# A change to a kernel

A Trainium2 kernel in Tile. Each change is traced through the code before it is run; then its result is given, and at the end why.

## The inputs

From the reference program:

~~~python
kernel_name = 'mk_gnn_ffn_d4_gnn_r8_5af5a5'
~~~

The reference program's inputs, by name, type and shape:

~~~text
x: float32 [1250, 512]
src: int32 [20000]
dst: int32 [20000]
edge_attr_4: float32 [20000, 4]
L0_gnn_W: float32 [512, 512]
L0_gnn_b: float32 [512]
L0_ffn_gate_w: float32 [8, 512]
L0_ffn_gate_b: float32 [8]
L0_ffn_w1: float32 [8, 512, 2048]
L0_ffn_b1: float32 [8, 2048]
L0_ffn_w2: float32 [8, 2048, 512]
L0_ffn_b2: float32 [8, 512]
L1_gnn_W: float32 [512, 512]
L1_gnn_W_edge: float32 [4, 512]
L1_gnn_att_src: float32 [4, 128]
L1_gnn_att_dst: float32 [4, 128]
L1_gnn_att_edge: float32 [4, 128]
L1_gnn_bias: float32 [512]
L1_gnn_gamma: float32 [512]
L1_gnn_beta: float32 [512]
L1_ffn_Wr: float32 [512, 8]
L1_ffn_br: float32 [8]
L1_ffn_W1: float32 [8, 512, 256]
L1_ffn_b1: float32 [8, 256]
L1_ffn_W2: float32 [8, 256, 512]
L1_ffn_b2: float32 [8, 512]
L2_gnn_W1: float32 [512, 1024]
L2_gnn_att_src1: float32 [4, 256]
L2_gnn_att_dst1: float32 [4, 256]
L2_gnn_b1: float32 [1024]
L2_gnn_W2: float32 [1024, 1024]
L2_gnn_att_src2: float32 [4, 256]
L2_gnn_att_dst2: float32 [4, 256]
L2_gnn_b2: float32 [1024]
L2_gnn_fcW: float32 [1024, 512]
L2_gnn_fcb: float32 [512]
L2_ffn_gfc1_w: float32 [512, 512]
L2_ffn_gfc1_b: float32 [512]
L2_ffn_gfc2_w: float32 [8, 512]
L2_ffn_gfc2_b: float32 [8]
L2_ffn_W1: float32 [256, 512]
L2_ffn_b1: float32 [256]
L2_ffn_W2: float32 [512, 256]
L2_ffn_b2: float32 [512]
L2_ffn_ln_g: float32 [512]
L2_ffn_ln_b: float32 [512]
L2_ffn_tv_W1: float32 [8, 256, 512]
L2_ffn_tv_b1: float32 [8, 256]
L2_ffn_tv_W2: float32 [8, 512, 256]
L2_ffn_tv_b2: float32 [8, 512]
L2_ffn_tv_ln_g: float32 [8, 512]
L2_ffn_tv_ln_b: float32 [8, 512]
L3_gnn_W_self: float32 [512, 512]
L3_gnn_W_neigh: float32 [512, 512]
L3_gnn_bias: float32 [512]
L3_gnn_gamma: float32 [512]
L3_gnn_beta: float32 [512]
L3_ffn_W_router: float32 [512, 32]
L3_ffn_b_router: float32 [32]
L3_ffn_W_up: float32 [8, 512, 1365]
L3_ffn_b_up: float32 [8, 1365]
L3_ffn_W_down: float32 [32, 1365, 512]
L3_ffn_b_down: float32 [32, 512]
~~~

## The kernel

This version passes the check below. Parts that the changes do not touch are left out, as marked.

~~~python
from contextlib import ExitStack
import concourse.bass as bass
import concourse.tile as tile
from concourse import mybir
from concourse._compat import with_exitstack
from concourse.masks import make_identity
F32 = mybir.dt.float32
F16 = mybir.dt.float16
BF16 = mybir.dt.bfloat16
I32 = mybir.dt.int32
U32 = mybir.dt.uint32
U16 = mybir.dt.uint16
AF = mybir.ActivationFunctionType
OP = mybir.AluOpType
AX = mybir.AxisListType
ds = bass.ds
N = 1250
E = 20000
D = 512
P = 125
NT = N // P
# ... lines 22 to 29 left out
class Net:
    def __init__(self, ctx, tc, a):
        self.ctx, self.tc, self.nc, self.a = ctx, tc, tc.nc, a
        nc = self.nc
        self.psum = ctx.enter_context(tc.tile_pool(name="psum", bufs=8, space=bass.MemoryType.PSUM))
        self.wst = ctx.enter_context(tc.tile_pool(name="wst", bufs=4))
# ... lines 36 to 39 left out
        self.iota = c.tile([128, N], F16, name="iota")
        nc.gpsimd.iota(self.iota, pattern=[[1, N]], base=0, channel_multiplier=0,
# ... lines 42 to 47 left out
        self.X = c.tile([P, NT, D], F32, name="X")
        self.CT = c.tile([P, NT, N], U16, name="CT")
# ... lines 50 to 52 left out
        self.wa = [c.tile([128, kt, 8], F32, name=f"wa{j}") for j, kt in ((1, 4), (2, 8))]
        self.mbd = tc.dram_tile([N, N], BF16, name="mbd")
    def pool(self, ctx, name, bufs=1):
        return ctx.enter_context(self.tc.tile_pool(name=name, bufs=bufs))
    def bank(self, name):
        return self.psum.tile([128, 512], F32, name=name, tag="b")
    def weights(self, src, p, n, name):
        w = self.wst.tile([128, 2048], F32, name=name, tag="w")
        dst = w[:p, :n]
        if len(src.shape) == 3:
            dst = dst.rearrange("p (k n) -> p k n", k=src.shape[1])
        self.nc.sync.dma_start(dst, src)
        return dst
# ... lines 66 to 69 left out
    def copy(self, out, in_):
        self.flip ^= 1
        if self.flip:
            self.nc.scalar.copy(out, in_)
        else:
            self.nc.vector.tensor_copy(out, in_)
    def rsqrt(self, pool, out, v, name):
# ... lines 77 to 80 left out
        nc.vector.reciprocal(out, s)
# ... lines 82 to 85 left out
    def layernorm(self, pool, out, x, name):
# ... lines 87 to 94 left out
        r = pool.tile([P, NT], F32, name=name + "_r")
# ... lines 96 to 99 left out
        for i in range(NT):
            if i % 2:
                nc.scalar.activation(out[:, i, :], x[:, i, :], AF.Identity,
                                     bias=nmr[:, i:i + 1], scale=r[:, i:i + 1])
# ... lines 104 to 106 left out
    def transposed(self, out, x, k0=0, kn=4):
        for c0, cn in CHUNKS:
            for k in range(kn):
                ps = self.bank("xt_ps")
                for i in range(cn // P):
                    self.nc.tensor.transpose(ps[:, i * P:(i + 1) * P],
                                             x[:, c0 // P + i, k * 128:(k + 1) * 128], self.ident[:P, :P])
                self.copy(out[:, k0 + k, c0:c0 + cn], ps[:, :cn])
    def normed(self, ctx, name, transposed=True):
        pool = self.pool(ctx, name)
        XN = pool.tile([P, NT, D], F32, name=name + "_xn")
        self.layernorm(pool, XN, self.X, name)
        XNT = None
        if transposed:
            XNT = pool.tile([128, 4, N], F32, name=name + "_xnt")
            self.transposed(XNT, XN)
        return XN, XNT
    def prelude(self):
        nc, tc, a = self.nc, self.tc, self.a
        X, ES, SI = self.X, self.ES, self.SI
        with ExitStack() as ctx:
# ... lines 128 to 134 left out
            nc.gpsimd.dma_start(X, a["x"].rearrange("(t p) d -> p t d", p=P))
# ... lines 136 to 153 left out
            nc.vector.tensor_reduce(blk, ge[:, 1:NT, :].rearrange("p b j -> p j b"), AX.X, OP.add)
# ... lines 155 to 179 left out
            add = p.tile([P, NT], F32, name="add")
            nc.vector.scalar_tensor_tensor(add, start[:P, :], float(GS), ps[:P, 0:NT], OP.mult, OP.add)
            nc.vector.tensor_scalar(add, add, -1.0, None, OP.add)
            nc.vector.tensor_tensor(scan, scan, add[:, :, None].to_broadcast([P, NT, EJ]), OP.add)
            nc.vector.tensor_tensor(scan, scan, oh, OP.mult)
            pos = p.tile([P, EJ], F32, name="pos")
            nc.vector.tensor_reduce(pos, scan.rearrange("p b j -> p j b"), AX.X, OP.add)
# ... lines 187 to 211 left out
        with ExitStack() as ctx:
            p = self.pool(ctx, "cnt")
            q = self.pool(ctx, "cnt2", bufs=6)
            C = p.tile([P, NT, N], F32, name="C")
# ... lines 216 to 218 left out
            cols = [(0, 512), (512, 512), (1024, N - 1024)]
            for g in range(NG):
                b = nc.vector.value_load(self.bgrp[0:1, g:g + 1], min_val=0, max_val=NT - 1)
                pss = [self.bank(f"c_ps{i}") for i in range(3)]
                for k in range(4):
# ... lines 224 to 226 left out
                    ohs = q.tile([128, N], F16, name="ohs")
                    nc.vector.tensor_scalar(ohs, self.iota, ES[:, t, 0:1], None, OP.is_equal)
                    for i, (c0, cn) in enumerate(cols):
                        nc.tensor.matmul(pss[i][:P, :cn], lhsT=ohd, rhs=ohs[:, c0:c0 + cn],
                                         start=k == 0, stop=k == 3)
                for i, (c0, cn) in enumerate(cols):
                    dst = C[:, ds(b, 1), c0:c0 + cn]
                    nc.vector.tensor_tensor(dst, dst, pss[i][:P, None, :cn], OP.add)
            deg = p.tile([P, NT], F32, name="deg")
            nc.vector.tensor_reduce(deg, C, AX.X, OP.add)
# ... lines 237 to 239 left out
            nc.vector.reciprocal(self.rdeg, d3)
            for t in range(NT):
                mb = q.tile([P, N], BF16, name="mb")
                nc.vector.tensor_scalar(mb, C[:, t, :], 0.0, -BIG, OP.is_equal, OP.mult)
                nc.gpsimd.dma_start(self.mbd[t * P:(t + 1) * P, :], mb)
            for s in range(NT):
                for c0, cn in CHUNKS:
                    ps = self.bank("ct_ps")
                    for i in range(cn // P):
                        nc.tensor.transpose(ps[:P, i * P:(i + 1) * P],
                                            C[:, c0 // P + i, s * P:(s + 1) * P], self.ident[:P, :P])
                    self.copy(self.CT[:, s, c0:c0 + cn], ps[:P, :cn])
    def l0_gnn(self):
        nc, a, X = self.nc, self.a, self.X
        with ExitStack() as ctx:
# ... lines 255 to 257 left out
            w = self.weights(a["L0_gnn_W"].rearrange("(k p) n -> p k n", p=128), 128, 2048, "g0w")
            bb = self.rowbc(p, a["L0_gnn_b"], D, "g0b")
            H = p.tile([P, NT, D], F32, name="g0h")
            for i in range(NT):
# ... lines 262 to 265 left out
                nc.scalar.activation(H[:, i, :], ps[:P, :], AF.Copy, scale=self.dinv[:, i:i + 1])
            for i in range(NT):
                ct = self.counts(q, i, "g0ct")
                ps = self.bank("g0_ps2")
                for s in range(NT):
                    nc.tensor.matmul(ps[:P, :], lhsT=ct[:, s, :], rhs=H[:, s, :],
# ... lines 272 to 275 left out
                nc.vector.scalar_tensor_tensor(X[:, i, :], t, 0.0, X[:, i, :], OP.max, OP.add)
    def counts(self, pool, i, name):
        ct = pool.tile([P, NT, P], F32, name=name)
        self.nc.gpsimd.tensor_copy(ct, self.CT[:, :, i * P:(i + 1) * P])
        return ct
    def router(self, ctx, XNT, w, b, ne, name):
# ... lines 282 to 289 left out
        nc.vector.tensor_reduce(mx, lg, AX.X, OP.max)
        nc.vector.tensor_tensor(lg, lg, mx[:, :, None].to_broadcast([P, NT, ne]), OP.subtract)
        nc.scalar.activation(lg, lg, AF.Exp)
        nc.vector.tensor_reduce(mx, lg, AX.X, OP.add)
        nc.vector.reciprocal(mx, mx)
        nc.vector.tensor_tensor(lg, lg, mx[:, :, None].to_broadcast([P, NT, ne]), OP.mult)
        return lg
    def logits(self, out, XNT, w, bias, ne, name):
        nc = self.nc
        ps = self.bank(name + "_ps")
# ... lines 300 to 303 left out
        nc.vector.tensor_tensor(out, ps[:P, :NT * ne].rearrange("p (t e) -> p t e", t=NT),
                                bias[:P, None, :].to_broadcast([P, NT, ne]), OP.add)
    def topk(self, p, wm, ne, k, rows, name, dup=False):
# ... lines 307 to 311 left out
        with ExitStack() as c2:
            q = self.pool(c2, name + "_t")
            wt = q.tile([ne, N], F32, name=name + "_wt")
            for c0, cn in CHUNKS:
                ps = self.bank(name + "_ps")
                for i in range(cn // P):
                    nc.tensor.transpose(ps[:ne, i * P:(i + 1) * P], wm[:, c0 // P + i, :],
                                        self.ident[:P, :P])
                self.copy(wt[:, c0:c0 + cn], ps[:ne, :cn])
# ... lines 321 to 348 left out
    def l0_ffn(self):
        nc, tc, a, X = self.nc, self.tc, self.a, self.X
        ne, cap, hid = 8, 187, 2048
        rows = [(0, 128), (128, cap - 128)]
        xnd = tc.dram_tile([N, D], F32, name="f0xn")
        xd = tc.dram_tile([N, D], F32, name="f0x")
        with ExitStack() as ctx:
# ... lines 356 to 360 left out
            with ExitStack() as c2:
                XN, XNT = self.normed(c2, "f0n")
                nc.gpsimd.dma_start(xnd.rearrange("(t p) d -> p t d", p=P), XN)
                nc.gpsimd.dma_start(xd.rearrange("(t p) d -> p t d", p=P), X)
# ... lines 365 to 374 left out
                for k in range(2):
                    nc.vector.tensor_tensor(mk[:, k], i2[:, :, k:k + 1].to_broadcast([P, NT, ne]),
                                            self.iota[:P, None, :ne].to_broadcast([P, NT, ne]), OP.is_equal)
# ... lines 378 to 382 left out
            for e in range(ne):
                xgt = q.tile([128, 4, cap], F32, name="f0xgt")
                xgs = []
                for r, (r0, rn) in enumerate(rows):
                    xg = q.tile([128, D], F32, name=f"f0xg{r}")
                    self.gather(xg[:rn, :], xnd, idx[:rn, r, e:e + 1])
                    xgs.append(xg)
                for k in range(4):
                    ps = self.bank("f0_ps")
                    for r, (r0, rn) in enumerate(rows):
                        nc.tensor.transpose(ps[:, r0:r0 + rn], xgs[r][:rn, k * 128:(k + 1) * 128],
                                            self.ident[:rn, :rn])
                    self.copy(xgt[:, k, :], ps[:, :cap])
                ht = q.tile([128, hid // 128, cap], F32, name="f0ht")
                w1 = a["L0_ffn_w1"][e].rearrange("(k p) (c n) -> c p k n", p=128, c=4)
                for c in range(4):
                    w = self.weights(w1[c], 128, 2048, "f0w1")
                    for f in range(4):
# ... lines 401 to 405 left out
                        nc.scalar.activation(ht[:, ft, :], ps[:, :cap], AF.Gelu, bias=b1[:, e, ft:ft + 1])
                w2 = a["L0_ffn_w2"][e].rearrange("(c f p) n -> c p f n", p=128, c=4)
                acc = [self.bank(f"f0_ps2{r}") for r in range(2)]
                for c in range(4):
                    w = self.weights(w2[c], 128, 2048, "f0w2")
                    for f in range(4):
                        for r, (r0, rn) in enumerate(rows):
                            nc.tensor.matmul(acc[r][:rn, :], lhsT=ht[:, 4 * c + f, r0:r0 + rn],
                                             rhs=w[:, f, :], start=c == 0 and f == 0, stop=False)
                for r, (r0, rn) in enumerate(rows):
# ... lines 416 to 420 left out
            nc.gpsimd.dma_start(X, xd.rearrange("(t p) d -> p t d", p=P))
    def l1_gnn(self):
        nc, tc, a, X, ES, SI = self.nc, self.tc, self.a, self.X, self.ES, self.SI
        nh, ch = 4, 128
        tw = nh * (ch + 1) + nh
        t1 = tc.dram_tile([N, tw], F32, name="t1")
        with ExitStack() as ctx:
# ... lines 428 to 432 left out
            with ExitStack() as c2:
                _, XNT = self.normed(c2, "g1n")
                q = self.pool(c2, "g1q")
                w = self.weights(a["L1_gnn_W"].rearrange("(k p) n -> p k n", p=128), 128, 2048, "g1w")
                att = q.tile([128, 3, D], F32, name="g1att")
                for j, nm in enumerate(("L1_gnn_att_src", "L1_gnn_att_dst", "L1_gnn_att_edge")):
# ... lines 439 to 443 left out
                for k in range(4):
                    for j in range(2):
                        nc.vector.tensor_tensor(tmp, w[:, k, :], att[:, j, :], OP.mult)
                        nc.vector.tensor_reduce(wa[:, k, j * nh:(j + 1) * nh],
                                                tmp.rearrange("p (h c) -> p h c", h=nh), AX.X, OP.add)
# ... lines 449 to 453 left out
                for k in range(4):
                    nc.vector.tensor_tensor(tmp, we[:, k, :], att[:, 2, :], OP.mult)
                    nc.vector.tensor_reduce(wf[:, k, :], tmp.rearrange("p (h c) -> p h c", h=nh),
                                            AX.X, OP.add)
# ... lines 458 to 464 left out
                es = q.tile([128, 4], F32, name="g1es")
                nc.vector.tensor_reduce(es, ES[:, :, 2:6].rearrange("p t k -> p k t"), AX.X, OP.add)
                ps = self.bank("g1_ps0")
                nc.tensor.matmul(ps[:, 0:4], lhsT=self.ones, rhs=es, start=True, stop=True)
# ... lines 469 to 482 left out
                for i in range(NT):
# ... lines 484 to 487 left out
                    self.copy(ACC[:, i, :, 0:ch], ps[:P, :].rearrange("p (h c) -> p h c", h=nh))
# ... lines 489 to 492 left out
                nc.vector.tensor_tensor(M, M, al[:P].to_broadcast([P, NT, nh]), OP.add)
# ... lines 494 to 496 left out
            with ExitStack() as c2:
                q = self.pool(c2, "g1f")
                q2 = self.pool(c2, "g1f2", bufs=2)
# ... lines 500 to 504 left out
                nc.vector.reciprocal(den, den)
                O = q.tile([P, NT, D], F32, name="g1o")
                ps = self.bank("g1_ps3")
                for i in range(NT):
                    ov = O[:, i, :].rearrange("p (h c) -> p h c", h=nh)
                    nc.vector.tensor_tensor(ov, ACC[:, i, :, 0:ch],
                                            den[:, i, :, None].to_broadcast([P, nh, ch]), OP.mult)
# ... lines 512 to 515 left out
                nc.vector.tensor_scalar(mu, ps, 1.0 / N, None, OP.mult)
                ps = self.bank("g1_ps4")
                for i in range(NT):
                    nc.vector.tensor_tensor(O[:, i, :], O[:, i, :], mu[:P, :], OP.subtract)
                    sq = q2.tile([P, D], F32, name="g1sq")
# ... lines 521 to 523 left out
                nc.vector.tensor_scalar(var, ps, 1.0 / N, EPS, OP.mult, OP.add)
# ... lines 525 to 527 left out
                for i in range(NT):
                    nc.vector.tensor_tensor(O[:, i, :], O[:, i, :], rs[:P, :], OP.mult)
                    nc.vector.tensor_tensor(X[:, i, :], X[:, i, :], bet[:P, :], OP.add)
                    nc.vector.tensor_tensor(X[:, i, :], X[:, i, :], O[:, i, :], OP.add)
    def l1_ffn(self):
        nc, tc, a, X = self.nc, self.tc, self.a, self.X
# ... lines 534 to 536 left out
        with ExitStack() as ctx:
# ... lines 538 to 543 left out
            nc.sync.dma_start(xs.rearrange("(g p) d -> p g d", p=128), z[:, None, :].to_broadcast([128, ng, D]))
# ... lines 545 to 559 left out
            i1 = p.tile([P, NT], F32, name="f1i1")
            nc.vector.tensor_copy(i1, i8[:, :, 0])
            mk = p.tile([P, ne, NT], F32, name="f1mk")
            nc.vector.tensor_tensor(mk, i1[:, None, :].to_broadcast([P, ne, NT]),
                                    self.iota[:P, :ne, None].to_broadcast([P, ne, NT]), OP.is_equal)
# ... lines 565 to 585 left out
            nc.vector.tensor_tensor(eg, self.iota[0:1, :ng, None].to_broadcast([1, ng, ne]),
                                    gend[0:1, None, :].to_broadcast([1, ng, ne]), OP.is_ge)
            es = p.tile([1, ng], F32, name="f1es")
            nc.vector.tensor_reduce(es, eg, AX.X, OP.add)
            nc.vector.tensor_scalar(es, es, float(ne - 1), None, OP.min)
            ei = p.tile([1, ng], I32, name="f1ei")
            nc.vector.tensor_copy(ei, es)
            nc.vector.tensor_tensor(gend, gend, gn, OP.subtract)
            nc.vector.tensor_tensor(inc, inc, tot, OP.subtract)
            nc.vector.scalar_tensor_tensor(inc, gend[:, :, None].to_broadcast([P, ne, NT]), 128.0, inc,
                                           OP.mult, OP.add)
            nc.vector.tensor_tensor(inc.rearrange("p e t -> p (e t)"), inc.rearrange("p e t -> p (e t)"),
                                    ps[:P, :ne * NT], OP.add)
            nc.vector.tensor_tensor(inc, inc, mk, OP.mult)
            pos = p.tile([P, NT], F32, name="f1pos")
            nc.vector.tensor_reduce(pos, inc.rearrange("p e t -> p t e"), AX.X, OP.add)
            posi = p.tile([P, NT], I32, name="f1posi")
            nc.vector.tensor_copy(posi, pos)
            for i in range(NT):
                st = nc.gpsimd.indirect_dma_start(
                    out=xs, out_offset=bass.IndirectOffsetOnAxis(ap=posi[:, i:i + 1], axis=0),
                    in_=XN[:, i, :], in_offset=None)
                tc.declare_no_dep(st.ins, group="f1xs", reason="every node has its own row")
                tc.add_to_no_dep_group("f1xs", st.ins)
            wsz = 4 * hid + 2 * D + 2
            for g in range(ng):
                r = nc.sync.value_load(ei[0:1, g:g + 1], min_val=0, max_val=ne - 1)
                w = w4.tile([128, wsz], F32, name="f1w")
                nc.sync.dma_start(w, a["L1_ffn_w"][ds(r, 1), :, :].rearrange("o p n -> (o p) n"))
                b2 = w4.tile([128, D], F32, name="f1b2")
                nc.sync.dma_start(b2, a["L1_ffn_b2"][ds(r, 1), :].to_broadcast([128, D]))
                xg = w4.tile([128, D], F32, name="f1xg")
                nc.scalar.dma_start(xg, xs[g * 128:(g + 1) * 128, :])
                w1 = w[:, :4 * hid].rearrange("p (k n) -> p k n", k=4)
                w2 = w[:, 4 * hid:4 * hid + 2 * D].rearrange("p (k n) -> p k n", k=2)
                ps = self.bank("f1_ps2")
                for k in range(4):
                    nc.tensor.transpose(ps[:, k * 128:(k + 1) * 128], xg[:, k * 128:(k + 1) * 128], self.ident)
                xt = q.tile([128, 4, 128], F32, name="f1xt")
                self.copy(xt.rearrange("p k n -> p (k n)"), ps)
                ps = self.bank("f1_ps3")
                for f in range(2):
                    for k in range(4):
                        nc.tensor.matmul(ps[:, f * 128:(f + 1) * 128], lhsT=w1[:, k, f * 128:(f + 1) * 128],
                                         rhs=xt[:, k, :], start=k == 0, stop=k == 3)
                h = q.tile([128, 2, 128], F32, name="f1h")
                for f in range(2):
                    nc.scalar.activation(h[:, f, :], ps[:, f * 128:(f + 1) * 128], AF.Relu,
                                         bias=w[:, wsz - 2 + f:wsz - 1 + f])
                ps = self.bank("f1_ps4")
                for f in range(2):
                    nc.tensor.matmul(ps, lhsT=h[:, f, :], rhs=w2[:, f, :], start=f == 0, stop=f == 1)
                y = q.tile([128, D], F32, name="f1y")
                nc.vector.tensor_tensor(y, ps, b2, OP.add)
                nc.scalar.dma_start(ys[g * 128:(g + 1) * 128, :], y)
            q2 = self.pool(ctx, "f1o", bufs=4)
            for i in range(NT):
                o = q2.tile([P, D], F32, name="f1og")
                self.gather(o, ys, posi[:, i:i + 1])
                nc.vector.tensor_tensor(X[:, i, :], X[:, i, :], o, OP.add)
    def row_to_dram(self, pool, dst, src, n, name):
        row = pool.tile([8, N], F32, name=name, tag="row")[:n, :]
        for c0, cn in CHUNKS:
            ps = self.bank(name + "_ps")
            for i in range(cn // P):
                self.nc.tensor.transpose(ps[:n, i * P:(i + 1) * P], src[:, c0 // P + i, :], self.ident[:P, :P])
            self.copy(row[:, c0:c0 + cn], ps[:n, :cn])
        self.nc.gpsimd.dma_start(dst, row)
    def gat(self, HT, H, kt, wa, W, bias, name):
        nc, tc = self.nc, self.tc
        nh = 4
        thirds = [(0, 417), (417, 417), (834, 416)]
        asd = tc.dram_tile([2 * nh, N], F32, name=name + "_as")
        qd = tc.dram_tile([2 * nh, N], F32, name=name + "_qd")
        with ExitStack() as ctx:
            p = self.pool(ctx, name)
            bc = p.tile([128, 2 * nh], F32, name=name + "_b")
            nc.gpsimd.dma_start(bc, bias)
            AC = p.tile([P, NT, 2 * nh], F32, name=name + "_ac")
            A8 = p.tile([P, NT, nh], F32, name=name + "_a8")
            A2 = p.tile([P, NT, nh], F32, name=name + "_a2")
# ... lines 667 to 672 stand in the diff
            pss = [self.bank(f"{name}_ps{c}") for c in range(3)]
            for k in range(kt):
                for c, (c0, cn) in enumerate(thirds):
                    nc.tensor.matmul(pss[c][:2 * nh, :cn], lhsT=wa[:, k, :], rhs=HT[:, k, c0:c0 + cn],
                                     start=k == 0, stop=k == kt - 1)
            for c, (c0, cn) in enumerate(thirds):
                nc.scalar.copy(rows[:, c0:c0 + cn], pss[c][:2 * nh, :cn])
            nc.sync.dma_start(asd, rows)
            asb = []
            for h in range(nh):
                t = qa.tile([P, N], F32, name=name + "_asb")
                nc.gpsimd.dma_start(t, asd[h:h + 1, :].to_broadcast([P, N]))
                asb.append(t)
            ps = self.bank(name + "_ps4")
            for i in range(NT):
                nc.tensor.transpose(ps[:P, i * 8:i * 8 + 8], rows[:, i * P:(i + 1) * P], self.ident[:8, :8])
            nc.vector.tensor_copy(AC, ps[:P, :NT * 8].rearrange("p (t e) -> p t e", t=NT))
            nc.vector.tensor_scalar(A8, AC[:, :, 0:nh], 0.8, None, OP.mult)
            nc.vector.tensor_scalar(A2, AC[:, :, 0:nh], 0.2, None, OP.mult)
            def maxima(h0):
                for i in range(NT):
                    mb = qm.tile([P, N], BF16, name=name + "_mb")
                    for r0, r1 in ((0, 112), (112, P)):
                        nc.sync.dma_start(mb[r0:r1, :], self.mbd[i * P + r0:i * P + r1, :])
                    for h in (h0, h0 + 1):
                        junk = qt.tile([P, N], F32, name=name + "_t")
                        nc.vector.tensor_tensor_reduce(junk, mb, asb[h], 1.0, -3e38, OP.add, OP.max,
                                                       accum_out=mx[:, i, h:h + 1])
                m, d, q = mx[:, :, h0:h0 + 2], AC[:, :, nh + h0:nh + h0 + 2], Q[:, :, h0:h0 + 2, :]
                nc.vector.tensor_tensor(m, m, d, OP.add)
                nc.vector.scalar_tensor_tensor(m, m, 0.2, m, OP.mult, OP.max)
                nc.vector.tensor_tensor(q[:, :, :, 0], d, m, OP.subtract)
                nc.vector.scalar_tensor_tensor(q[:, :, :, 1], d, 0.2, m, OP.mult, OP.subtract)
            def turned(h0):
                q = Q[:, :, h0:h0 + 2, :]
                qr = qa.tile([4, N], F32, name=name + "_asb")
                for c0, cn in CHUNKS:
                    ps = self.bank(name + "_ps5")
                    for i in range(cn // P):
                        nc.tensor.transpose(ps[:4, i * P:(i + 1) * P],
# ... lines 713 to 777 stand in the diff
            p = self.pool(ctx, "g2")
            HT = p.tile([128, 8, N], F32, name="g2ht")
            with ExitStack() as c2:
                q = self.pool(c2, "g2n")
                XN = q.tile([P, NT, D], F32, name="g2xn")
                self.layernorm(q, XN, X, "g2")
                self.transposed(HT, XN)
            with ExitStack() as c2:
                q = self.pool(c2, "g2h")
                H = q.tile([P, NT, 4 * 256], F32, name="g2hh")
                for j, kt in ((1, 4), (2, 8)):
                    self.gat(HT, H, kt, self.wa[j - 1], a[f"L2_gnn_W{j}"], a[f"L2_gnn_b{j}"], f"g2{j}")
            with ExitStack() as c2:
                q = self.pool(c2, "g2f")
                fb = self.rowbc(q, a["L2_gnn_fcb"], D, "g2fb")
                for i in range(NT):
# ... lines 794 to 805 stand in the diff
        with ExitStack() as ctx:
            XN, XNT = self.normed(ctx, "f2n")
            p = self.pool(ctx, "f2")
            q = self.pool(ctx, "f2q", bufs=2)
            gb1 = p.tile([128, 4], F32, name="f2gb1")
            nc.gpsimd.dma_start(gb1, a["L2_ffn_gfc1_b"])
            g2w = p.tile([128, 4, ne], F32, name="f2g2w")
            nc.gpsimd.dma_start(g2w, a["L2_ffn_gfc2_w"].rearrange("(k p) e -> p k e", p=128))
            g2b = self.rowbc(p, a["L2_ffn_gfc2_b"], ne, "f2g2b")
            g2c = p.tile([ne, 1], F32, name="f2g2c")
            nc.gpsimd.dma_start(g2c, a["L2_ffn_gfc2_b"].rearrange("(e o) -> e o", o=1))
            b1 = p.tile([128, 2], F32, name="f2b1")
            nc.gpsimd.dma_start(b1, a["L2_ffn_b1"])
            tb1 = p.tile([128, ne, 2], F32, name="f2tb1")
            nc.gpsimd.dma_start(tb1, a["L2_ffn_tv_b1"])
            tb2 = p.tile([ne + 1, D], F32, name="f2tb2")
            nc.gpsimd.dma_start(tb2[:ne, :], a["L2_ffn_tv_b2"])
            nc.gpsimd.dma_start(tb2[ne:ne + 1, :], a["L2_ffn_b2"].rearrange("(o d) -> o d", o=1))
            lnw = []
            for nm in ("g", "b"):
                base = self.rowbc(p, a["L2_ffn_ln_" + nm], D, "f2ln" + nm)
                tv = p.tile([ne, D], F32, name="f2tv" + nm)
                nc.gpsimd.dma_start(tv, a["L2_ffn_tv_ln_" + nm])
                nc.vector.tensor_tensor(tv, tv, base[:ne, :], OP.subtract)
                ps = self.bank("f2_ps0")
                nc.tensor.matmul(ps, lhsT=self.ones[:ne, :], rhs=tv, start=True, stop=True)
                nc.vector.scalar_tensor_tensor(base, ps, 0.03, base, OP.mult, OP.add)
                lnw.append(base)
            w = self.weights(a["L2_ffn_gfc1_w"].rearrange("(k p) n -> p k n", p=128), 128, 2048, "f2gw")
            gs = p.tile([128, 4, len(CHUNKS)], F32, name="f2gs")
            for f in range(4):
                for c, (c0, cn) in enumerate(CHUNKS):
                    ps = self.bank("f2_ps1")
                    for k in range(4):
                        nc.tensor.matmul(ps[:, :cn], lhsT=w[:, k, f * 128:(f + 1) * 128], rhs=XNT[:, k, c0:c0 + cn],
                                         start=k == 0, stop=k == 3)
                    junk = q.tile([128, 512], F32, name="f2junk")
                    nc.scalar.activation(junk[:, :cn], ps[:, :cn], AF.Relu, bias=gb1[:, f:f + 1],
                                         accum_out=gs[:, f, c:c + 1])
            gm = p.tile([128, 4], F32, name="f2gm")
            nc.vector.tensor_reduce(gm, gs, AX.X, OP.add)
            nc.vector.tensor_scalar(gm, gm, 1.0 / N, None, OP.mult)
            ps = self.bank("f2_ps2")
            for k in range(4):
                nc.tensor.matmul(ps[:, :ne], lhsT=gm[:, k:k + 1].to_broadcast([128, 128]), rhs=g2w[:, k, :],
                                 start=k == 0, stop=k == 3)
            g = p.tile([128, ne], F32, name="f2g")
            nc.vector.tensor_tensor(g, ps[:, :ne], g2b, OP.add)
            ps = self.bank("f2_ps3")
            for k in range(4):
                nc.tensor.matmul(ps[:ne, 0:1], lhsT=g2w[:, k, :], rhs=gm[:, k:k + 1], start=k == 0, stop=k == 3)
            gc = p.tile([ne, 1], F32, name="f2gc")
            nc.vector.tensor_tensor(gc, ps[:ne, 0:1], g2c, OP.add)
            g9 = p.tile([ne + 1, 128], F32, name="f2g9")
            nc.vector.memset(g9, 1.0)
            nc.vector.tensor_copy(g9[:ne, :], gc.to_broadcast([ne, 128]))
            for e in range(ne):
                nc.vector.scalar_tensor_tensor(b1, tb1[:, e, :], g[:, e:e + 1], b1, OP.mult, OP.add)
            wm = []
            for nm, kt in (("W1", 4), ("W2", 2)):
                m = p.tile([128, 4 * hid], F32, name="f2m" + nm)
                nc.sync.dma_start(m.rearrange("p (k n) -> p k n", k=kt),
                                  a["L2_ffn_" + nm].rearrange("(k p) n -> p k n", p=128))
                tvs = a["L2_ffn_tv_" + nm].rearrange("e (k p) n -> e p k n", p=128)
                for e in range(ne):
                    t = self.weights(tvs[e], 128, 4 * hid, "f2tv")
                    mv = m.rearrange("p (k n) -> p k n", k=kt)
                    nc.vector.scalar_tensor_tensor(mv, t, g[:, e:e + 1], mv, OP.mult, OP.add)
                wm.append(m.rearrange("p (k n) -> p k n", k=kt))
            h = p.tile([128, 2, N], F32, name="f2h")
            for c0, cn in CHUNKS:
                for f in range(2):
                    ps = self.bank("f2_ps4")
                    for k in range(4):
                        nc.tensor.matmul(ps[:, :cn], lhsT=wm[0][:, k, f * 128:(f + 1) * 128],
                                         rhs=XNT[:, k, c0:c0 + cn], start=k == 0, stop=k == 3)
                    nc.scalar.activation(h[:, f, c0:c0 + cn], ps[:, :cn], AF.Relu, bias=b1[:, f:f + 1])
            for i in range(NT):
                ps = self.bank("f2_ps5")
                for f in range(2):
# ... lines 886 to 890 left out
    def add_normed(self, pool, h, gamma, beta, name):
        nc, X = self.nc, self.X
        self.layernorm(pool, h, h, name)
        for i in range(NT):
            nc.vector.tensor_tensor(h[:, i, :], h[:, i, :], gamma[:P, :], OP.mult)
            nc.gpsimd.tensor_tensor(X[:, i, :], X[:, i, :], beta[:P, :], OP.add)
            nc.vector.tensor_tensor(X[:, i, :], X[:, i, :], h[:, i, :], OP.add)
    def l3_gnn(self):
        nc, a = self.nc, self.a
        with ExitStack() as ctx:
# ... lines 901 to 903 left out
            wn = self.weights(a["L3_gnn_W_neigh"].rearrange("(k p) n -> p k n", p=128), 128, 2048, "g3wn")
            ws = self.weights(a["L3_gnn_W_self"].rearrange("(k p) n -> p k n", p=128), 128, 2048, "g3ws")
# ... lines 906 to 910 left out
            for i in range(NT):
# ... lines 912 to 915 left out
                self.copy(Y[:, i, :], ps[:P, :])
            h = p.tile([P, NT, D], F32, name="g3h")
            for i in range(NT):
                ps = self.bank("g3_ps1")
                for k in range(4):
                    nc.tensor.matmul(ps[:P, :], lhsT=XNT[:, k, i * P:(i + 1) * P], rhs=ws[:, k, :],
                                     start=k == 0, stop=False)
                nc.tensor.matmul(ps[:P, :], lhsT=self.ones[0:1, :P], rhs=bb, start=False, stop=True)
                nc.scalar.copy(h[:, i, :], ps[:P, :])
# ... lines 925 to 932 left out
    def l3_ffn(self, out):
        nc, tc, a, X = self.nc, self.tc, self.a, self.X
# ... lines 935 to 938 left out
        xnd = tc.dram_tile([N, D], F32, name="f3xn")
        with ExitStack() as ctx:
# ... lines 941 to 944 left out
            with ExitStack() as c2:
                XN, XNT = self.normed(c2, "f3n")
                nc.gpsimd.dma_start(xnd.rearrange("(t p) d -> p t d", p=P), XN)
                nc.gpsimd.dma_start(out.rearrange("(t p) d -> p t d", p=P), X)
# ... lines 949 to 953 left out
            def gathered(g):
                xgt[g] = q.tile([128, 4, gs * k], F32, name="f3xgt")
                xgs = []
                for j in range(gs):
# ... lines 958 to 960 left out
                    xgs.append(xg)
                for c in range(4):
# ... lines 963 to 966 left out
                    self.copy(xgt[g][:, c, :], ps[:, :gs * k])
            def up(g, c):
# ... lines 969 to 973 left out
                w = self.weights(a["L3_ffn_W_up"][g, :, 4 * f0 * 128:4 * (f0 * 128 + cn)], 128, 4 * cn, "f3wu")
                w = w.rearrange("p (k n) -> p k n", k=4)
                for f in range(f0, min(f0 + 4, nf)):
# ... lines 977 to 981 left out
                    nc.scalar.activation(ht[g][:fr[f], f, :], ps[:fr[f], :gs * k], AF.Silu,
                                         bias=bu[:fr[f], g, f:f + 1])
            def down(g, ph):
# ... lines 985 to 989 left out
                ws = []
                for j in range(j0, j0 + 2):
# ... lines 992 to 998 left out
                    ws.append(w)
                for f in range(f0, f1):
                    n = 128 if f < nf - 1 else fr[-1] + 1
                    for h in range(2):
                        j = j0 + h
                        nc.tensor.matmul(ps[64 * h:64 * h + k, :], lhsT=ht[g][:n, f, j * k:(j + 1) * k],
                                         rhs=ws[h][:n, f - f0, :], start=f == 0, stop=f == nf - 1)
# ... lines 1006 to 1023 left out
    def l1_edges(self, ctx, ACC, AM, AE, t1):
        nc, tc, ES, SI = self.nc, self.tc, self.ES, self.SI
        nh, ch, nb = 4, 128, 7
# ... lines 1027 to 1035 left out
        with ExitStack() as c3:
# ... lines 1037 to 1061 left out
            nc.vector.tensor_scalar(T[:, :, 0:nb], bt[:, None, :].to_broadcast([128, nh, nb]), C, None, OP.mult)
            nc.vector.tensor_scalar(T[:, :, nb:2 * nb], bt[:, None, :].to_broadcast([128, nh, nb]), -C, C,
# ... lines 1064 to 1076 left out
        def onehot(g):
            oh = q4.tile([128, 4, P], F32, name="oh")
            nc.vector.tensor_tensor(oh, self.iota[:, None, :P].to_broadcast([128, 4, P]),
                                    ES[:, 4 * g:4 * g + 4, 1:2].to_broadcast([128, 4, P]), OP.is_equal)
# ... lines 1081 to 1092 left out
        def turned(g):
# ... lines 1094 to 1101 left out
            nc.scalar.copy(R, pc[:nr + 3 * nh, :GS])
            ohT = q.tile([P, GS], F32, name="ohT")
            nc.scalar.copy(ohT, ps[:P, :])
            v["R"], v["ohT"] = R, ohT
        def spread(g):
            v = st[g]
            v["mx"] = []
            for h in range(nh):
                ps = self.bank("mx_ps")
                nc.tensor.matmul(ps[:P, :], lhsT=SEL[:, h, :], rhs=v["R"], start=True, stop=True)
                v["mx"].append(ps)
        def maxima(g):
            v = st[g]
            gm = q.tile([P, nh], F32, name="gm")
            for h in range(nh):
                nc.vector.tensor_reduce(gm[:, h:h + 1], v["mx"][h][:P, :], AX.X, OP.max)
# ... lines 1118 to 1128 left out
            nc.scalar.activation(co, co, AF.Exp)
# ... lines 1130 to 1137 left out
        def weights_of(g):
# ... lines 1139 to 1144 left out
            nc.scalar.activation(ex, ex, AF.Exp)
            v["ex"] = ex
        def scaled(g):
            v = st[g]
            gv = v["G"][:, :, 0:nh * (ch + 1)].rearrange("p k (h c) -> p k h c", h=nh)
            nc.vector.tensor_tensor(gv[:, 0], gv[:, 0], v["ex"][:, 0, :, None].to_broadcast([128, nh, ch + 1]), OP.mult)
# ... lines 1151 to 1161 left out
        def added(g):
            v = st.pop(g)
            for h in range(nh):
                dst = ACC[:, ds(v["b"], 1), h, :]
                c0 = (h % 2) * (ch + 1)
                nc.vector.scalar_tensor_tensor(dst, dst, v["co"][:, h:h + 1],
                                               v["ac"][h // 2][:P, None, c0:c0 + ch + 1], OP.mult, OP.add)
# ... lines 1169 to 1172 left out
        ctx.enter_context(tc.manual_schedule(engines={E.DVE, E.Activation, E.PE}))
# ... lines 1174 to 1191 left out
    def l2_scores(self):
        nc, a = self.nc, self.a
        with ExitStack() as ctx:
            p = self.pool(ctx, "wa")
            for j, (wa, kt) in enumerate(zip(self.wa, (4, 8))):
# ... lines 1197 to 1199 left out
                nb = 2048 // (kt * 128)
                for b0 in range(0, 8, nb):
                    w = self.weights(a[f"L2_gnn_WT{j + 1}"][b0 // nb], 128, 2048, "wa_w")
                    w = w.rearrange("p (b k) -> p b k", b=nb)
                    for h in range(b0 // 2, (b0 + nb) // 2):
                        for k in range(kt):
# ... lines 1206 to 1209 left out
                v = ps[:, :kt * 8].rearrange("p (k h j) -> p k j h", k=kt, h=4)
                for jj in range(2):
                    nc.scalar.copy(wa[:, :, 4 * jj:4 * jj + 4], v[:, :, jj, :])
# ... lines 1213 to 1227 left out
def _layout_l3(i):
# ... lines 1229 to 1237 left out
    i["L3_ffn_W_down_last"] = np.concatenate([wd[:, full:], i.pop("L3_ffn_b_down")[:, None, :]], axis=1)
def _layout_l1f(i):
    import numpy as np
    w1, w2, b1 = i.pop("L1_ffn_W1"), i.pop("L1_ffn_W2"), i.pop("L1_ffn_b1")
# ... lines 1242 to 1246 left out
def _layout_l2(i):
    import numpy as np
    for j in (1, 2):
# ... lines 1250 to 1254 left out
        att = [i.pop(f"L2_gnn_att_{t}{j}").reshape(8, 128).T for t in ("src", "dst")]
# ... lines 1256 to 1281 left out
def kernel(**inputs):
# ... lines 1283 to 1291 left out
    out = nc.dram_tensor("out_0_dram", (N, D), F32, kind="ExternalOutput").ap()
# ... lines 1293 to 1296 left out
~~~

## The check

Each version is built for the chip and then run in the instruction-level simulator with its race detector on. The run must end, and the outputs must be finite and agree with the reference within bounds. A version can fail by a data race, a semaphore race, a deadlock, NaN or inf, wrong values, a read of memory that it has not written, or a refusal by the build. The simulator fills memory that was never written with NaN and refuses most reads of bytes that still belong to an earlier tile. Tile gives a tile its slot at its first write; tiles of one tag take their slots in the order in which the code first writes them, while other ready work may be reordered; a deadlock over slots is found when the kernel is built.

## Change 1, to the kernel above

~~~diff
--- before.py
+++ after.py
@@ -667,6 +667,8 @@
             Q = p.tile([P, NT, nh, 2], F32, name=name + "_q")
             mx = p.tile([P, NT, nh], F32, name=name + "_mx")
             rows = self.wst.tile([128, 2048], F32, name=name + "_rows", tag="w")[:2 * nh, :N]
+            tiny = p.tile([128, 1], F32, name=name + "_tiny")
+            nc.vector.memset(tiny, 1e-16)
             qa = self.pool(ctx, name + "a", bufs=3)
             qm = self.pool(ctx, name + "m", bufs=2)
             qt = self.pool(ctx, name + "t", bufs=3)
@@ -713,65 +715,78 @@
                                             q[:, c0 // P + i].rearrange("p h j -> p (h j)"), self.ident[:P, :P])
                     nc.scalar.copy(qr[:, c0:c0 + cn], ps[:4, :cn])
                 nc.sync.dma_start(qd[2 * h0:2 * h0 + 4, :], qr)
-            def projected(hf):
-                ws = [self.weights(W[hf, g], 128, 2048, name + "w").rearrange("p (k n) -> p k n", k=4)
-                      for g in range(kt // 4)]
-                for i in range(NT):
+            ws = [[self.weights(W[hf, g], 128, 2048, name + "w").rearrange("p (k n) -> p k n", k=4)
+                   for g in range(kt // 4)] for hf in range(2)]
+            def projected(hf, i0, i1):
+                for i in range(i0, i1):
                     ps = self.bank(name + "_ps6")
                     for k in range(kt):
-                        nc.tensor.matmul(ps[:P, :], lhsT=HT[:, k, i * P:(i + 1) * P], rhs=ws[k // 4][:, k % 4, :],
+                        nc.tensor.matmul(ps[:P, :], lhsT=HT[:, k, i * P:(i + 1) * P], rhs=ws[hf][k // 4][:, k % 4, :],
                                          start=k == 0, stop=k == kt - 1)
                     nc.scalar.copy(H[:, i, hf * D:(hf + 1) * D], ps[:P, :])
             maxima(0)
-            projected(0)
+            projected(0, 0, NT)
+            projected(1, 0, 3)
             turned(0)
             maxima(2)
-            projected(1)
-            q1 = self.pool(ctx, name + "e")
-            sums = q1.tile([P, N], F32, name=name + "_sum")
+            projected(1, 3, NT)
+            sums = p.tile([P, N], F32, name=name + "_sum")
             q2 = self.pool(ctx, name + "r", bufs=2)
-            def finish(h, accs):
-                hs = [HT[:, 2 * h + f, :] for f in range(2)]
+            qb, es, accs = {}, {}, {}
+            def terms(h):
+                qb[h] = []
+                for j in range(2):
+                    t = self.wst.tile([128, 2048], F32, name=name + "_qb", tag="w")[:P, :N]
+                    nc.sync.dma_start(t, qd[2 * h + j:2 * h + j + 1, :].to_broadcast([P, N]))
+                    qb[h].append(t)
+            def exponentials(h, s):
+                e = es[h, s] = qt.tile([P, N], F32, name=name + "_t")
+                nc.vector.scalar_tensor_tensor(e, qb[h][0], A8[:, s, h:h + 1], qb[h][1], OP.add, OP.max)
+                nc.scalar.activation(e, e, AF.Exp, bias=A2[:, s, h:h + 1])
+                nc.vector.scalar_tensor_tensor(e, e, 1.0, self.CT[:, s, :], OP.min, OP.mult)
+            def aggregated(h, s):
+                e = es.pop((h, s))
+                if s == 0:
+                    accs[h] = [[self.bank(f"{name}_acc{f}{c}") for c in range(3)] for f in range(2)]
+                for f in range(2):
+                    for c, (c0, cn) in enumerate(thirds):
+                        nc.tensor.matmul(accs[h][f][c][:, :cn], lhsT=H[:, s, h * 256 + f * 128:h * 256 + (f + 1) * 128],
+                                         rhs=e[:, c0:c0 + cn], start=s == 0, stop=s == NT - 1)
+                if s == 0:
+                    if h > 0:
+                        finish(h - 1)
+                    nc.gpsimd.tensor_copy(sums, e)
+                else:
+                    nc.gpsimd.tensor_tensor(sums, sums, e, OP.add)
+            def evacuated(h):
+                for f in range(2):
+                    for c, (c0, cn) in enumerate(thirds):
+                        nc.scalar.copy(HT[:, 2 * h + f, c0:c0 + cn], accs[h][f][c][:, :cn])
+            def finish(h):
                 for c, (c0, cn) in enumerate(thirds):
                     ps = self.bank(name + "_ps7")
                     nc.tensor.matmul(ps[:, :cn], lhsT=self.ones[:P, :], rhs=sums[:, c0:c0 + cn], start=True, stop=True)
-                    r = q2.tile([128, 417], F32, name=name + "_r")
-                    nc.vector.tensor_scalar(r[:, :cn], ps[:, :cn], 1e-16, None, OP.add)
-                    nc.vector.reciprocal(r[:, :cn], r[:, :cn])
+                    r = q2.tile([128, 417], F32, name=name + "_r")[:, :cn]
+                    nc.scalar.activation(r, ps[:, :cn], AF.Identity, bias=tiny)
+                    nc.vector.reciprocal(r, r)
+                    o = HT[:, 2 * h:2 * h + 2, c0:c0 + cn]
+                    nc.vector.tensor_tensor(o, o, r[:, None, :].to_broadcast([128, 2, cn]), OP.mult)
                     for f in range(2):
-                        o = hs[f][:, c0:c0 + cn]
-                        nc.vector.tensor_tensor(o, o, r[:, :cn], OP.mult)
-                        nc.scalar.activation(o, o, AF.Relu, bias=bc[:, 2 * h + f:2 * h + f + 1])
-            last = None
-            for h in range(nh):
-                qb = []
-                for j in range(2):
-                    t = self.wst.tile([128, 2048], F32, name=name + "_qb", tag="w")[:P, :N]
-                    nc.gpsimd.dma_start(t, qd[2 * h + j:2 * h + j + 1, :].to_broadcast([P, N]))
-                    qb.append(t)
-                accs = [[self.bank(f"{name}_acc{f}{c}") for c in range(3)] for f in range(2)]
-                for s in range(NT):
-                    e = qt.tile([P, N], F32, name=name + "_t")
-                    nc.vector.scalar_tensor_tensor(e, qb[0], A8[:, s, h:h + 1], qb[1], OP.add, OP.max)
-                    nc.scalar.activation(e, e, AF.Exp, bias=A2[:, s, h:h + 1])
-                    nc.vector.scalar_tensor_tensor(e, e, 1.0, self.CT[:, s, :], OP.min, OP.mult)
-                    for f in range(2):
-                        for c, (c0, cn) in enumerate(thirds):
-                            nc.tensor.matmul(accs[f][c][:, :cn], lhsT=H[:, s, h * 256 + f * 128:h * 256 + (f + 1) * 128],
-                                             rhs=e[:, c0:c0 + cn], start=s == 0, stop=s == NT - 1)
-                    if s == 0 and h == 1:
+                        nc.scalar.activation(o[:, f], o[:, f], AF.Relu, bias=bc[:, 2 * h + f:2 * h + f + 1])
+            steps = [(h, s) for h in range(nh) for s in range(NT)]
+            terms(0)
+            exponentials(0, 0)
+            for n, (h, s) in enumerate(steps):
+                if s == 0 and h + 1 < nh:
+                    if h == 1:
                         turned(2)
-                    if s == 0 and last is not None:
-                        finish(*last)
-                    if s == 0:
-                        nc.gpsimd.tensor_copy(sums, e)
-                    else:
-                        nc.gpsimd.tensor_tensor(sums, sums, e, OP.add)
-                for f in range(2):
-                    for c, (c0, cn) in enumerate(thirds):
-                        nc.scalar.copy(HT[:, 2 * h + f, c0:c0 + cn], accs[f][c][:, :cn])
-                last = (h, accs)
-            finish(*last)
+                    terms(h + 1)
+                if n + 1 < len(steps):
+                    exponentials(*steps[n + 1])
+                aggregated(h, s)
+                if s == NT - 1:
+                    evacuated(h)
+            finish(nh - 1)
     def l2_gnn(self):
         nc, a, X = self.nc, self.a, self.X
         with ExitStack() as ctx:
@@ -794,12 +809,17 @@
                     nc.gpsimd.tensor_tensor(X[:, i, :], X[:, i, :], fb[:P, :], OP.add)
                 fw = a["L2_gnn_fcW"].rearrange("(c k p) n -> c p k n", c=2, p=128)
                 ws = [self.weights(fw[c], 128, 2048, "g2fw") for c in range(2)]
-                for i in range(NT):
-                    ps = self.bank("g2_ps")
-                    for k in range(8):
-                        nc.tensor.matmul(ps[:P, :], lhsT=HT[:, k, i * P:(i + 1) * P], rhs=ws[k // 4][:, k % 4, :],
-                                         start=k == 0, stop=k == 7)
-                    nc.vector.tensor_tensor(X[:, i, :], X[:, i, :], ps[:P, :], OP.add)
+                for tiles in (range(0, 6), range(6, NT)):
+                    pss = {}
+                    for ks in (range(0, 6), range(6, 8)):
+                        for i in tiles:
+                            if i not in pss:
+                                pss[i] = self.bank("g2_ps")
+                            for k in ks:
+                                nc.tensor.matmul(pss[i][:P, :], lhsT=HT[:, k, i * P:(i + 1) * P],
+                                                 rhs=ws[k // 4][:, k % 4, :], start=k == 0, stop=k == 7)
+                    for i in tiles:
+                        nc.vector.tensor_tensor(X[:, i, :], X[:, i, :], pss[i][:P, :], OP.add)
     def l2_ffn(self):
         nc, a, X = self.nc, self.a, self.X
         ne, hid = 8, 256
~~~

### Trace

**Step 1. The hunks.**
- Hunk 1: adds `tiny`, a `[128, 1]` F32 tile in pool `p`, filled with 1e-16 by VectorE.
- Hunk 2a: all weights are taken up front as `ws[hf][g]` (tag `w`, four slots). `projected` is split over `i0, i1`.
- Hunk 2b: `sums` moves from its own pool to `p`. The `qb` loads move from the gpsimd to the sync queue, again tag `w`.
- Hunk 2c: the head loop becomes a software pipeline: `terms`, `exponentials` one step ahead (pool `qt`, three slots), `aggregated` (six PSUM banks), `evacuated`, and `finish` one head late. `turned(2)` moves ahead of `terms(2)`.
- Hunk 2d: in `finish`, the add of 1e-16 becomes an `AF.Identity` activation, and two multiplies become one over `[128, 2, cn]`.
- Hunk 3: the output projection runs in batches of six and four tiles, k 0–5 and then 6–7, one bank each.

**Step 2. `tiny` and space.** The memset precedes `bias=tiny`, and no other line writes those bytes. Scale-and-bias in fp32 gives `ps + 1e-16`, as the removed add did. ScalarE may read PSUM, and a `[128,1]` bias is a form the engine takes. `sums` is still 5000 bytes per partition, counted once, so the growth is one column. The resident tiles' lines are left out, so no full total can be formed.

**Step 3. Tag `w`, first weights.** Could four weights plus `rows` exceed four slots? Take kt=8. `rows` is written first by `nc.scalar.copy(rows[...])`. Weights 1–3 take the remaining slots, and weight 4 needs the slot of `rows`. The last readers of `rows` are `nc.sync.dma_start(asd, rows)` and the `ps4` transposes, both before the weights in the code. Neither depends on a weight. The fourth load may hold back the `mb` loads on sync for a while, but the transposes need only `rows`, the identity and a bank. With kt=4 there are just two weights.

**Step 4. The `asb` pool next to this.** `qa` has three slots and four `asb` tiles. `asb[3]`, loaded on the gpsimd queue, waits for `asb[0]`, which is last read in `maxima(0)`. Does `maxima(0)` now depend on something behind that load? It needs `mb` from sync, `asb[0]`, `asb[1]` and `AC`. Sync now carries the weight loads first, and of this call's tiles those wait only for `rows` (step 3). Nothing in the chain sits behind `asb[3]` on gpsimd, so no cycle forms. `turned(0)` takes a slot after `maxima(0)`, and `turned(2)` one after `maxima(2)`.

**Step 5. Tag `w`, the `qb` tiles.**
- `terms(0)`: two slots, from `ws[0]` at kt=8, last read in `projected(0, 0, NT)`.
- `terms(1)`, at n=0: two more, from `ws[1]`, last read in `projected(1, 3, NT)`, which is ahead in the code.
- `terms(2)`, at n=10: the slots of `qb[0]`. Its last reader is `exponentials(0, 9)`, issued at n=8.
- `terms(3)`, at n=20: the slots of `qb[1]`, last read by `exponentials(1, 9)` at n=18.

Each release comes from code already issued. At the second `gat`, `rows` finds `qb` slots whose readers have all been issued.

**Step 6. Is `qd` written before it is read?** `turned(0)` writes `qd[0:4]`. `terms(0)` reads rows 0–1 and `terms(1)` reads rows 2–3. At n=10, `if h == 1: turned(2)` writes rows 4–7, and then `terms(2)` reads 4–5; `terms(3)` reads 6–7 at n=20. No row is read early in code order. The store and the loads now share the sync queue, and the DMA page warns that one queue does not order a read after a write. Here `qd` is a `tc.dram_tile`, so the tile's read-after-write tracking supplies the completion wait. The first use of `Q[:, :, 2:4]` by `turned(2)` follows `maxima(2)`.

**Step 7. `qt`, three slots.** Before the loop, e(0,0) exists. At n=0, e(0,1) is made and then e(0,0) is consumed. At n=9, e(1,0) is made while e(0,9) is live. At n=10, e(1,1) is made before `aggregated(1, 0)`; live are e(1,0), e(1,1) and perhaps e(0,9), still in its gpsimd add. That is three at most. The fourth, e(1,2), waits for e(0,9), whose matmuls and add are already issued. At n=39 the guard `n + 1 < len(steps)` stops the lookahead. The lookup `es.pop((h, s))` always finds its key.

**Step 8. PSUM banks.** Could the accumulators of two heads overlap, needing 12 of 8? At n=9, `evacuated(0)` is issued after the last matmuls. At n=10, `turned(2)` uses `ps5` banks, then `accs[1]` takes six. `finish(0)` then needs three `ps7` banks with two left. The third waits for the first, which is freed by the `AF.Identity` read placed before it in the loop. For head 3, `finish(nh - 1)` runs after `evacuated(3)`. Each bank holds one accumulation group, `start=s == 0` to `stop=s == NT - 1`, 417 fp32 at most, so no `first_mm` clears another group's bits. The Trainium skill's PSUM page makes two engines on one bank and quadrant an error; each bank here is a tile of its own, with matmul before read tracked.

**Step 9. `sums`.** At (1,0), `finish(0)` is issued before `nc.gpsimd.tensor_copy(sums, e)`. The ones-matmul therefore reads the complete total of head 0, whose last add was issued at (0,9). The copy waits as write after read. Can that wait close a loop? `finish(0)` needs head 0's adds and a bank, neither of which depends on the copy. The copy holds only e(1,0).

**Step 10. `HT` written over its own input.** `evacuated(0)` overwrites `HT[:, 0:2]`. Every `projected` read of `HT` is earlier in code, since `projected(1, 3, NT)` comes before the loop. Splitting 0–3 and 3–10 covers ten tiles once, and `H` is complete before the first aggregate. Scaling head h reads slices that `evacuated(h)` has written. `o[:, f]` is `[128, cn]`, and its bias column `2 * h + f` is unchanged. Multiplying `o` in place by the broadcast `r` touches identical addresses on input and output. Both SBUF inputs start at partition 0, so the two-quadrant hazard is absent.

**Step 11. Changed engines.** The `qb` loads are uncast F32 broadcasts, legal for HWDGE. A row of 1250 elements over 125 partitions stays far below 65,535 descriptors. GpSimd handles only SBUF `sums` and `e`, never PSUM.

**Step 12. Hunk 3.** Batch one opens six banks; k runs 0–5 for tiles 0–5, then 6–7. The start is at k=0 and the stop at k=7, each in its own bank. Batch two opens four: two are free and two come from batch one's VectorE adds, issued before it. `ws[k // 4]` picks slot 0 for k 0–3 and slot 1 for k 4–7. Each `X` tile is added once, and the sums are unchanged.

**Step 13. Weighing.** No fault emerged. The riskiest new access is `terms(2)` reading `qd` just after `turned(2)` stored it on the same queue; the call order together with the tracked `dram_tile` closes it. The remaining doubt is the unformed space total and the builder's handling of four weights plus `rows`. The forecast is a pass.

Verdict before the run: it passes the check (chance of passing: 87 in 100).

### Result

The version passed the check. It also gave the right result on a Trainium2 chip.

## Why change 1 passed

A near version produced NaN or inf:

~~~text
NonfiniteError: dt.float32@g22_t_13656_set:[[1250, 125], [1, 1250]]_acted has 111 nonfinite elements, 0.07104%
~~~

From that version to this one:

~~~diff
--- before.py
+++ after.py
@@ -754,4 +754,6 @@
                                          rhs=e[:, c0:c0 + cn], start=s == 0, stop=s == NT - 1)
                 if s == 0:
+                    if h > 0:
+                        finish(h - 1)
                     nc.gpsimd.tensor_copy(sums, e)
                 else:
@@ -783,6 +785,4 @@
                     exponentials(*steps[n + 1])
                 aggregated(h, s)
-                if s == 0 and h > 0:
-                    finish(h - 1)
                 if s == NT - 1:
                     evacuated(h)
~~~

The easiest place to break is the single `sums` tile, shared by all four heads. In `aggregated`, at `s == 0` of head h, `finish(h - 1)` stands before `nc.gpsimd.tensor_copy(sums, e)`. Tile tracks reads and writes in the order the code states them, so the ones-matmul reads head h-1's ten-tile total, and the copy waits as a write after a read.

In the near version `finish(h - 1)` came after `aggregated(h, s)`. The copy had already replaced the total, so heads 0 to 2 were divided by head h's `e` from source tile 0 alone. Tracking cannot help: it faithfully orders the read after the wrong write. Since `e` is multiplied by `self.CT[:, s, :]`, a destination with no edge from that tile sums to zero. `bias=tiny` then leaves 1e-16, and the reciprocal is about 1e16.

The message names `g22_t`, a tile of the second `gat` call, at an activation: 111 of 1250 × 125 elements. Likely the first call wrote huge values into `HT`, and the second call's `AF.Exp` on scores made from them overflowed; the message does not show the intermediate values. The deciding rule comes from the code: read a reused accumulator before it is restarted.

The trace in hindsight. The forecast was right. Step 9 decided it: `finish(0)` is issued before `nc.gpsimd.tensor_copy(sums, e)` and so reads the complete total of head 0, which is the very order the near version lacked. Step 13 ranked the `qd` read as riskiest, but step 9 had already closed the `sums` risk. The pass settles the two doubts left in step 13: the space total that could not be formed in step 2, because the resident tiles' lines are left out, and four weights plus `rows` in the four slots of tag `w`.

To carry over. When a software pipeline delays the finish of one round into the next, check that every read of a reused accumulator is stated before the write that restarts it, since dependency tracking keeps the stated order even when it is the wrong one.
